# A change to a kernel

A Trainium2 kernel in raw Bass for eight cores. Each change is traced through the code before it is run; then its result is given, and at the end why.

## The inputs

From the reference program:

~~~python
kernel_name = 'mk_vit_tower_d1_tok_img1024_r4_29ede4'
~~~

The reference program's inputs, by name, type and shape, before any split over the cores:

~~~text
x: float32 [32, 3, 256, 256]
L0_tok_scharr: float32 [2, 1, 3, 3]
L0_attn_Wq: float32 [256, 1024]
L0_attn_Wk: float32 [256, 1024]
L0_attn_Wv: float32 [256, 1024]
L0_attn_W_pre_th: float32 [16, 16]
L0_attn_W_post_th: float32 [16, 16]
L0_attn_mem_k: float32 [16, 4, 64]
L0_attn_mem_v: float32 [16, 4, 64]
L0_attn_head_scale_params: float32 [1, 16, 1, 1]
L0_attn_Wg: float32 [256, 1024]
L0_attn_bg: float32 [1024]
L0_attn_Wo: float32 [1024, 256]
L0_ffn_w1: float32 [256, 1024]
L0_ffn_b1: float32 [1024]
L0_ffn_w2: float32 [1024, 256]
L0_ffn_b2: float32 [256]
~~~

## The kernel

This version passes the check below. Parts that the changes do not touch are left out, as marked.

~~~python
from contextlib import ExitStack
import concourse.bass as bass
from concourse import mybir
# ... lines 4 to 9 stand in the diff
NORM_EPS = 1e-12
QK_SCALE = 10.0
TOPK = 64
MASKED = -1e30
# ... lines 14 to 19 stand in the diff
    2: (("cur", "softmax"),),
    3: (("cur", "softmax"), ("first", "first_k_rows", 1)),
    4: (("cur", "softmax"), ("next", "load_x"), ("cur", "v", 0, 1)),
# ... lines 23 to 38 left out
SCHEDULE = {
    0: (("prev", "values", 0, 3), ("cur", "softmax"), ("prev", "values", 3, 4), ("prev", "gate_heads", 0, 3),
        ("prev", "move_h"), ("prev", "gate_heads", 3, 4), ("next", "load_x"), ("cur", "v", 0, 1), ("next", "gray")),
# ... lines 42 to 49 left out
    8: (("prev", "add_project"), ("next", "q", 1, 3), ("cur", "softmax"), ("prev", "norm2"), ("next", "q", 3, 4)),
    9: (("cur", "softmax"), ("next", "k", 0, 1), ("next", "sum_q"), ("next", "root_q", 1, 2)),
    10: (("next", "root_q", 0, 1), ("cur", "softmax"), ("next", "k", 1, 4)),
    11: (("cur", "softmax"), ("next", "sum_k"), ("prev", "xn2_t"), ("next", "root_k", 0, 1)),
    12: (("cur", "softmax"), ("prev", "add_b2"), ("prev", "ffn_up", 0, 1), ("next", "dots1", 0, 8),
        ("next", "root_k", 1, 2), ("next", "dots1", 8, 16)),
    13: (("cur", "softmax"), ("next", "k_rows"), ("next", "dots0", 0, 4), ("prev", "ffn_up", 1, 2),
        ("next", "dots0", 4, 8)),
    14: (("cur", "softmax"), ("prev", "ffn_up", 2, 4)),
    15: (("prev", "ffn_down", 0, 2), ("cur", "softmax"), ("prev", "add_output")),
}
LAST_SCHEDULE = {
    0: (("prev", "values", 0, 1), ("prev", "gate_heads", 0, 1), ("prev", "values", 1, 2),
        ("prev", "gate_heads", 1, 2), ("cur", "softmax"), ("prev", "values", 2, 4), ("cur", "v", 0, 1)),
    1: (("prev", "gate_heads", 2, 3), ("cur", "softmax")),
    2: (("cur", "softmax"), ("prev", "move_h"), ("prev", "gate_heads", 3, 4)),
# ... lines 66 to 68 left out
    6: (("cur", "softmax"), ("prev", "project")),
    7: (("prev", "add_project"), ("cur", "softmax")),
    8: (("cur", "v", 4, 5), ("cur", "softmax")),
    9: (("cur", "softmax"),),
    10: (("cur", "softmax"), ("prev", "norm2")),
    11: (("cur", "gate", 3, 4), ("own", "own_values", 0), ("prev", "xn2_t"), ("prev", "add_b2"), ("cur", "softmax")),
    12: (("cur", "softmax"), ("own", "own_project", 0)),
    13: (("own", "own_norm", 0), ("cur", "softmax"), ("prev", "ffn_up", 0, 4), ("prev", "ffn_down", 0, 1)),
    14: (("cur", "softmax"), ("prev", "ffn_down", 1, 2), ("own", "own_xn_t", 0), ("prev", "add_output"),
        ("own", "own_b2", 0)),
    15: (("own", "own_up", 0), ("own", "own_down", 0), ("cur", "softmax")),
}
OWN_STEPS = ("own_values", "own_project", "own_norm", "own_xn_t", "own_b2", "own_up", "own_down")
FIRST_STEPS = (("first_edges", 0), ("first_moments", 0), ("first_edges", 1), ("first_moments", 1), ("first_norm", 0),
# ... lines 83 to 89 left out
    def __call__(self, sem, events=1):
        self.seen[sem.name] = (sem, self.seen.get(sem.name, (sem, 0))[1] + events)
        return self.seen[sem.name][1]
    def peek(self, sem, events=1):
# ... lines 94 to 99 left out
def vit_layer(nc, x, scharr, Wq, Wk, Wv, W_pre, W_post, mem_k, mem_v, head_scale, Wg, bg, Wo, w1, b1, w2, b2, out):
    B, C, N, D = x.shape
    H, MEM, DH = mem_k.shape
    HD = H * DH
    KT = D // P
    TT = N // P
    FT = HD // P
    WF = w1.shape[1] // P
    J = MEM + N
    R = P // H
    NB = N // R
    NP = NB // 2
    J0 = MEM + P
    I1 = P - R
    REST = J - 2 * P
    assert H * R == P and TT == 2 and KT == 2 and 2 * DH == P and WF == FT == 8 and 0 < REST <= R
    def cols(b):
        return MEM + R * (b + 1)
    ORDER = [p for n in range(NP // 2) for p in (NP - 1 - n, n)]
    LAST_ORDER = ORDER[:5] + [6, 4, 7, 2, 5, 3, 9, 11, 8, 10, 12]
    assert NP == 16 and sorted(LAST_ORDER) == sorted(ORDER)
    FIRST_ORDER = [2, 6, 4, 3, 0, 5, 1, 15, 13, 14, 11, 12, 9, 10, 8, 7]
    assert sorted(FIRST_ORDER) == sorted(ORDER) and FIRST_ORDER[-1] == ORDER[-1] and LAST_ORDER[:AHEAD + 2] == ORDER[:AHEAD + 2]
    def later(s, n, order):
        return ((s + n) % NP, order if s + n < NP else ORDER)
    def before(s, order):
        return (s - 1, order) if s else (NP - 1, ORDER)
    def new_tile(s, order):
        return all((p < NP // 2) != (order[s] < NP // 2) for p in order[:s])
# ... lines 129 to 134 stand in the diff
            return "all", 0, 0
        drop = n - TOPK
        low = drop // 8 + 1
        return ("low", low, drop % 8) if low < 8 else ("top", TOPK // 8, 7)
    with ExitStack() as ctx:
        def sb(name, shape):
            return ctx.enter_context(nc.sbuf_tensor(name, shape, F32))
        def sem(name):
            return ctx.enter_context(nc.semaphore(name))
# ... lines 144 to 153 left out
        post_mix = sb("post_mix", [P, P])
        table_warm = sb("table_warm", [P, 1])
        future = sb("future", [P, R])
        half_sel = sb("half_sel", [P, 2])
        power = sb("power", [P, 1])
        x_in = sb("x_in", [P, C, TT, D])
# ... lines 160 to 165 left out
        xn = sb("xn", [P, TT, D])
# ... lines 167 to 177 left out
        scores = sb("scores", [P, 4, 2, J])
        probs = sb("probs", [P, 2, 2, J])
        work = sb("work", [P, 2, J])
        mix_n = sb("mix_n", [P, 2, 2, P])
# ... lines 182 to 184 left out
        stats = sb("stats", [P, TT, 6])
        mv = sb("mv", [P, 2, TT, 2])
        rstd = sb("rstd", [P, 2, TT])
# ... lines 188 to 204 stand in the diff
        roots = {"q": root_q, "k": root_k}
        v_rest = edge_hi[0:REST, :]
        pt_rest = edge_lo[0:REST].rearrange("p a b c -> p (a b c)")[:, 0:H * R].rearrange("p (h r) -> p h r", h=H)
        banks = [ctx.enter_context(nc.psum_tensor(f"bank{i}", [P, 512], F32)) for i in range(4)]
        score_ps = [ctx.enter_context(nc.psum_tensor(f"score_ps{i}", [P, 512], F32)) for i in range(2)]
        pt_ps = [ctx.enter_context(nc.psum_tensor(f"pt_ps{i}", [P, 512], F32)) for i in range(2)]
# ... lines 211 to 222 left out
        gray_halo = sem("gray_halo")
        const_pe = sem("const_pe")
        const_act = sem("const_act")
# ... lines 226 to 235 stand in the diff
        first_x_here = sem("first_x_here")
        first_gray = sem("first_gray")
        x_here = sem("x_here")
# ... lines 239 to 265 left out
        by_row_here = [sem(f"by_row_here{i}") for i in range(2)]
        by_row_scaled = [sem(f"by_row_scaled{i}") for i in range(2)]
        by_row_free = [sem(f"by_row_free{i}") for i in range(2)]
# ... lines 269 to 276 stand in the diff
        pt_full = [sem(f"pt_full{k}") for k in range(2)]
        pt_free = [sem(f"pt_free{k}") for k in range(2)]
        block = ctx.enter_context(nc.Block())
        ONE_BANK = ("project", "xn_t", "xn2_t", "sum_q", "sum_k", "k_rows", "own_project", "own_xn_t", "own_down")
        TWO_BANKS = ("first_edges", "own_values", "own_up")
        CHUNKS = ("values", "v", "gate", "edges", "q", "k", "dots1", "dots0", "ffn_up")
        HALF_BANK = ("first_q", "first_k")
        TILE_BANK = ("mem_k", "first_xn_t", "first_sum_q", "first_sum_k", "first_k_rows")
        def units(whose, step, *part):
            if step in ONE_BANK or step == "ffn_down" and part[0] == 0:
                return [step]
            if step in TWO_BANKS:
                return [f"{step}.{n}" if whose == "own" else f"{step}.{part[0]}.{n}" for n in range(2)]
# ... lines 290 to 294 left out
        def rotate(steps, among=(0, 1, 2, 3)):
            names = [u for step in steps for u in units(*step)]
            return {u: among[n % len(among)] for n, u in enumerate(names)}
# ... lines 298 to 304 left out
        def run(eng, settle, prologue, background, core, after=None):
# ... lines 306 to 334 left out
        def _(sp):
            tally = Tally(sp)
            def prologue():
# ... lines 338 to 365 left out
                for dst, src in ((wg_sb, Wg), (w1_sb, w1)):
                    sp.dma_start(dst[:], src.rearrange("(k p) n -> p k n", p=P)).then_inc(loaded_pe, 16)
                sp.dma_start(w2_sb[:], w2.rearrange("(k p) n -> p k n", p=P)).then_inc(loaded_pe, 16)
            def regroup(s, order):
# ... lines 370 to 375 left out
                for k in range(2):
                    b = 2 * p + k
                    src = dots0 if b < NB // 2 else dots1
                    i0 = R * (b % (NB // 2))
                    sp.dma_start(by_row[:, r, k, 0:n], src[i0:i0 + R, :, 0:n]).then_inc(by_row_here[r], 16)
# ... lines 381 to 398 left out
        def _(pool):
            tally = Tally(pool)
            def chain(ins):
                ins.then_inc(pool_step, 1)
# ... lines 403 to 436 left out
            def constants():
# ... lines 438 to 451 left out
                for e in range(2):
                    chain(pool.tensor_scalar(dots0[mem, 0, DH * e:DH * e + DH], dots1[mem, 5 + e, 0:DH], total[mem, 0, 1:2], 1.0,
                                             ALU.mult, ALU.mult))
                pool.sem_inc(const_pe, 1)
                pool.sem_inc(const_act, 1)
            def normalise_prepare(w, t0=0, t1=TT):
                pool.wait_ge(mv_ready, tally(mv_ready, t1 - t0))
                rs, sh = rstd[:, w, t0:t1], shift[:, w, t0:t1]
                chain(pool.tensor_scalar(rs, mv[:, w, t0:t1, 1], LN_EPS, 1.0, ALU.add, ALU.mult))
                chain(pool.tensor_tensor(rs, rs, power[:].to_broadcast([P, t1 - t0]), ALU.pow))
                chain(pool.tensor_tensor(sh, mv[:, w, t0:t1, 0], rs, ALU.mult))
                chain(pool.tensor_scalar(sh, sh, -1.0, 1.0, ALU.mult, ALU.mult))
                pool.sem_inc(rstd_ready, 1)
            def inverse_root(norms):
                chain(pool.tensor_scalar(norms, norms, NORM_EPS * NORM_EPS, 1.0, ALU.max, ALU.mult))
                chain(pool.tensor_tensor(norms, norms, power[:].to_broadcast([P, H]), ALU.pow))
            def spread_root(t):
                inverse_root(root_k[:, t])
                chain(pool.tensor_scalar(k_spread[:, t].rearrange("p (r h) -> p r h", h=H),
                                         root_k[:, t].unsqueeze(1).to_broadcast([P, R, H]), 1.0, 1.0, ALU.mult, ALU.mult))
            def mask_future(s, order):
                pool.wait_ge(scores_copied, tally(scores_copied))
# ... lines 474 to 480 stand in the diff
                if s == 0 or order is FIRST_ORDER and new_tile(s, order):
                    pool.wait_ge(k_rows_ready, tally(k_rows_ready))
                pool.wait_ge(by_row_here[r], tally(by_row_here[r], 32))
                keys = by_row[:, r, :, MEM:n]
                ins = pool.tensor_tensor(keys, keys, k_rows[:, 0:n - MEM].unsqueeze(1).to_broadcast([P, 2, n - MEM]), ALU.mult)
                if s < NP - 1:
                    ins.then_inc(by_row_scaled[r], 1)
                    return
                chain(ins)
                pool.sem_inc(by_row_scaled[r], 1)
                pool.sem_inc(k_rows_free, 1)
            def core(s, order, first, last):
                if s is None:
                    scale_rows(0, order)
                    for n in range(AHEAD):
                        scale_rows(n + 1, order)
                        mask_future(n, order)
                    return
                if s + AHEAD < NP or not last:
# ... lines 500 to 505 stand in the diff
                    rs = rstd[:, 0, lo:lo + 1]
                    chain(pool.tensor_scalar(rs, mv[:, 0, lo, 1:2], LN_EPS, 1.0, ALU.add, ALU.mult))
                    chain(pool.tensor_tensor(rs, rs, power[:], ALU.pow))
                    pool.sem_inc(rstd_tile, 1)
                if step == "own_norm" and lo == 0:
# ... lines 511 to 519 left out
                if step == "scale_wo":
                    pool.wait_ge(loaded_wo, tally(loaded_wo, 16))
                    for f in range(FT):
                        chain(pool.tensor_scalar(wo_sb[:, f, :], wo_sb[:, f, :], head_scale_in[:, f:f + 1], 0.5, ALU.mult, ALU.mult))
                if step == "own_b2":
                    pool.wait_ge(xn2_done, tally(xn2_done))
                    chain(pool.tensor_tensor(h_new[:, lo], h_new[:, lo], b2_sb[:], ALU.add))
# ... lines 527 to 563 left out
        def _(pe):
# ... lines 565 to 587 left out
            def score_products(s, order):
# ... lines 589 to 592 left out
                for at, ks, n in score_parts(p):
                    mm = pe.matmul(score_ps[r][:, at:at + len(ks) * n], pre_mix[:], by_row[:, r, ks[0]:ks[-1] + 1, 0:n],
                                   start=True, stop=True)
                mm.then_inc(score_full[r], 1)
            def post_products(s, order):
                for k in range(2):
                    b = 2 * order[s] + k
                    n = cols(b)
                    pe.wait_ge(mix_ready, tally(mix_ready))
                    pe.wait_ge(pt_free[k], tally(pt_free[k]))
                    tiles = [(j, min(j + P, n)) for j in range(0, n, P)]
                    for t, (j0, j1) in enumerate(tiles):
                        last_mm = pe.matmul(pt_ps[k][0:j1 - j0, P * t:P * t + P], probs[:, s % 2, k, j0:j1], mix_n[:, s % 2, k, :],
                                            start=True, stop=True)
                    last_mm.then_inc(pt_full[k], 1)
            def core(s, order, first, last):
                if s is None:
                    for n in range(AHEAD):
# ... lines 611 to 617 stand in the diff
                if lo == 0:
                    for k in range(2):
                        pe.wait_ge(pt_free[k], tally.peek(pt_free[k]))
                    pe.wait_ge(mem_v_here, tally(mem_v_here, 16))
                for g in range(lo, hi):
                    u = f"values.{g}"
                    ps = take_bank(u)
                    for f in (2 * g, 2 * g + 1):
                        for n, (vals, pt, i0) in enumerate(((v_sb[:, 0], pt0, 0), (v_sb[:, 1], pt1, I1), (v_rest, pt_rest, N - R))):
# ... lines 627 to 631 left out
            def project():
# ... lines 633 to 635 left out
                for t in range(TT):
# ... lines 637 to 649 left out
            def sums_of_squares(u, of, tiles):
                ps = take_bank(u)
                for t in tiles:
                    for f in range(FT):
                        at = H * t + 2 * f
# ... lines 655 to 695 left out
            def background(step, i, lo=0, hi=1):
# ... lines 697 to 708 left out
                if step == "own_up":
                    copied("own_xn_t")
                    for n, full_sem in enumerate((pe_act, pe_dve)):
# ... lines 712 to 768 left out
                if step == "ffn_down":
# ... lines 770 to 778 left out
                    if hi == TT:
                        mm.then_inc(pe_dve[BANK["ffn_down"]], 1)
# ... lines 781 to 826 left out
                if step == "first_k_rows":
                    pe.wait_ge(k_root_ready, tally(k_root_ready))
                    u = f"{step}.{lo}"
                    pe.transpose(take_bank(u)[:, 0:P], k_spread[:, lo, :], ident[:]).then_inc(pe_act[BANK[u]], 1)
                if step == "k_rows":
                    pe.wait_ge(k_root_ready, tally(k_root_ready))
                    ps = take_bank(step)
                    for t in range(TT):
                        mm = pe.transpose(ps[:, P * t:P * t + P], k_spread[:, t, :], ident[:])
                    mm.then_inc(pe_act[BANK[step]], 1)
                if step == "dots0":
                    for u in range(lo, hi):
                        copied(f"first_k.0.{u // 4}" if i is None else f"k.{u // 2}")
                        h = 4 * (u // 2) + u % 2
                        dots(f"first_dots0.{u}" if i is None else f"dots0.{u}", 0, [h, h + 2], J0)
            run(pe, tally.settle, prologue, background, core, lambda: post_products(NP - 1, LAST_ORDER))
        @block.scalar
        def _(act):
            tally = Tally(act)
            at = {}
# ... lines 847 to 849 left out
            def both(ins, u, ready):
                ins.then_inc(act_step, 1)
                act.wait_ge(act_step, tally(act_step))
                act.sem_inc(bank_free[BANK[u]], 1)
                act.sem_inc(ready, 1)
            def free(ins, u):
                ins.then_inc(bank_free[BANK[u]], 1)
# ... lines 857 to 863 stand in the diff
                act.activation(table_warm[:], table_warm[:], ACT.Exp)
            def constants():
                act.wait_ge(const_act, tally(const_act))
                ps = full("mem_k.0")
                for e in range(2):
                    rows = slice(DH * e, DH * e + DH)
                    src = ps[rows, 0:H * MEM].rearrange("p (f e m) -> p f e m", e=2, m=MEM)[:, :, e, :]
# ... lines 871 to 900 stand in the diff
                    n = cols(b)
                    act.wait_ge(pt_full[k], tally(pt_full[k]))
                    for t, j0 in enumerate(range(0, n, P)):
                        m = min(P, n - j0)
                        src = pt_ps[k][0:m, P * t:P * t + P].rearrange("p (r h) -> p h r", h=H)
                        dst = (pt0[0:m, :, R * b:R * b + R], pt1[0:m, :, R * b - I1:R * b - I1 + R] if b >= NB // 2 - 1 else None,
                               pt_rest)[t]
                        ins = act.copy(dst, src)
                    ins.then_inc(pt_free[k], 1)
            def core(s, order, first, last):
# ... lines 911 to 923 stand in the diff
                act.wait_ge(rstd_ready, tally(rstd_ready))
                for t in range(TT):
                    act.activation(xn[:, t], src[:, t], ACT.Identity, bias=shift[:, w, t:t + 1], scale=rstd[:, w, t:t + 1]
                                   ).then_inc(xn_ready, 1)
            def background(step, i, lo=0, hi=1):
                if step == "own_norm" and lo == 0:
                    act.wait_ge(rstd_ready, tally(rstd_ready))
                    act.activation(xn[:, lo], h_new[:, lo], ACT.Identity, bias=shift[:, 0, lo:lo + 1], scale=rstd[:, 0, lo:lo + 1]
# ... lines 932 to 934 left out
                if step == "first_edges":
                    for k, dst in enumerate((h_new, h_mid)):
                        u = f"{step}.{lo}.{k}"
                        ins = act.activation(dst[:, lo], full(u)[:, 0:D], ACT.Abs, scale=0.5)
                        both(ins, u, abs_ready) if k == 1 else free(ins, u)
                if step == "first_xn_t":
                    u = f"{step}.{lo}"
                    free(act.copy(xn_t[:, :, MEM + P * lo:MEM + P * lo + P], full(u)[:, 0:KT * P].rearrange("p (c n) -> p c n", c=KT)), u)
                if step in ("first_q", "first_k"):
                    toks = slice(P * lo, P * lo + P)
                    fs = slice(FT // 2 * hi, FT // 2 * (hi + 1))
                    dst = q_t if step == "first_q" else k_t[:, :, MEM:J]
                    u = f"{step}.{lo}.{hi}"
                    ps = full(u)[:].rearrange("p (f n) -> p f n", n=P)
                    act.copy(dst[:, fs, toks], ps)
                    free(act.activation(squares[step[-1]][:, fs, toks], ps, ACT.Square), u)
                if step in ("first_sum_q", "first_sum_k"):
                    u = f"{step}.{lo}"
                    both(act.copy(roots[step[-1]][:, lo], full(u)[:, H * lo:H * lo + H]), u, sums_ready)
                if step == "first_k_rows":
                    u = f"{step}.{lo}"
                    both(act.copy(k_rows[:, P * lo:P * lo + P], full(u)[:, 0:P]), u, k_rows_ready)
                if step == "own_xn_t":
                    ps = full(step)
                    both(act.copy(xn_t[:, :, P * lo:P * lo + P], ps[:, 0:KT * P].rearrange("p (c n) -> p c n", c=KT)), step, xn2_done)
                if step == "own_up":
                    u = "own_up.0"
                    ps = full(u)
                    for f in range(WF // 2):
                        ins = act.activation(q_t[:, f, P * lo:P * lo + P], ps[:, P * f:P * f + P], ACT.Relu, bias=b1_sb[:, f:f + 1])
                    free(ins, u)
                if step == "load_x":
# ... lines 967 to 975 stand in the diff
                    for h in range(lo, hi):
                        u = f"first_dots1.{h}" if i is None else f"dots1.{h}"
                        ps = full(u)
                        ins = act.mul(dots1[:, h, :], ps[:, 0:J], root_q[:, 1, h:h + 1])
                        both(ins, u, dots_ready) if h == H - 1 else free(ins, u)
                if step == "dots0":
                    for n in range(lo, hi):
                        u = f"first_dots0.{n}" if i is None else f"dots0.{n}"
                        ps = full(u)
                        h = 4 * (n // 2) + n % 2
                        for e in range(2):
                            ins = act.mul(dots0[:, h + 2 * e, :], ps[:, J0 * e:J0 * e + J0], root_q[:, 0, h + 2 * e:h + 2 * e + 1])
                        both(ins, u, dots_ready) if n == 7 else free(ins, u)
                if step == "k_rows":
                    ps = full(step)
                    act.wait_ge(k_rows_free, tally(k_rows_free))
                    both(act.copy(k_rows[:], ps[:, 0:N]), step, k_rows_ready)
                if step == "v":
                    for n in range(lo, hi):
# ... lines 995 to 997 left out
                        if n == 4:
                            for g in range(4):
                                ins = act.copy(v_rest[:, HD // 4 * g:HD // 4 * (g + 1)], ps[32 * g:32 * g + REST, 0:HD // 4])
                            free(ins, u)
                            continue
                        ins = act.copy(v_sb[:, jt, 512 * half:512 * half + 512], ps[:])
# ... lines 1004 to 1006 left out
                        ins.then_inc(act_step, 1)
# ... lines 1008 to 1011 left out
                if step == "gate":
                    for n in range(lo, hi):
                        u = f"gate.{n}"
                        ps = full(u)
                        for e in range(2):
                            f = 2 * n + e
                            ins = act.activation(gate_t[:, f, :], ps[:, N * e:N * e + N], ACT.Tanh,
                                                 bias=half_bg[:, f:f + 1], scale=0.5)
# ... lines 1020 to 1027 left out
                if step == "edges":
                    if lo == 0:
                        act.wait_ge(h_kept, tally(h_kept))
                    for k, dst in ((0, h_new[:]), (1, abs_v))[lo:hi]:
                        u = f"edges.{k}"
                        ps = full(u)
                        ins = act.activation(dst, halves(ps), ACT.Abs, scale=0.5)
                        both(ins, u, abs_ready) if k == 1 else free(ins, u)
                if step == "ffn_up":
                    for n in range(lo, hi):
                        u = f"ffn_up.{n}"
                        ps = full(u)
                        for e in range(2):
                            f = 2 * n + e
                            ins = act.activation(wide[:, f, :], ps[:, N * e:N * e + N], ACT.Relu, bias=b1_sb[:, f:f + 1])
# ... lines 1043 to 1047 left out
                if step in ("q", "k"):
                    dst = q_t if step == "q" else k_t[:, :, MEM:J]
# ... lines 1050 to 1058 left out
            act.wait_ge(out_stored, tally(out_stored, 16 * (1 + TT)))
        @block.vector
        def _(dve):
# ... lines 1062 to 1065 left out
            def make_first_gray():
                dve.wait_ge(first_x_here, tally(first_x_here, 16))
                inner = gray[:, :, 1:D + 1]
                dve.tensor_scalar(inner, x_in[:, 0], GRAY[0], None, ALU.mult).then_inc(dve_step, 1)
# ... lines 1070 to 1077 left out
            def prologue():
                dve.wait_ge(loaded_filters, tally(loaded_filters, 16))
                dve.wait_ge(taps_ready, tally(taps_ready))
                for k in range(2):
                    for dy in range(3):
                        for dx in range(3):
                            tap = dots1[:, 3, 9 * k + 3 * dy + dx:9 * k + 3 * dy + dx + 1]
                            band = bands[:, k, dx, :]
                            if dy == 0:
                                ins = dve.tensor_scalar(band, dots1[:, dy, 0:P], tap, None, ALU.mult)
                            else:
                                ins = dve.scalar_tensor_tensor(out=band, in0=dots1[:, dy, 0:P], scalar=tap, in1=band,
                                                               op0=ALU.mult, op1=ALU.add)
                            ins.then_inc(dve_step, 1)
# ... lines 1092 to 1099 left out
            def memory_norms():
                dve.wait_ge(const_dve, tally(const_dve))
                mem = slice(0, H * MEM)
                dve.scalar_tensor_tensor(out=dots0[mem, 1, 0:DH], in0=dots1[mem, 5, 0:DH], scalar=1.0,
                                         in1=dots1[mem, 5, 0:DH], op0=ALU.mult, op1=ALU.mult,
                                         accum_out=total[mem, 0, 0:1]).then_inc(mv_ready, 1)
            def views(s, order):
                p = order[s]
                return ([plan(2 * p + k) for k in range(2)],
# ... lines 1109 to 1179 stand in the diff
                for t in range(TT):
                    dve.wait_ge(dve_step, tally(dve_step))
                    dve.bn_aggr(mv[:, w, t, :], stats[:, t, :]).then_inc(mv_ready, 1)
            def gate_heads(lo, hi):
                for g in range(lo, hi):
                    u = f"values.{g}"
                    ps = full(u)
                    fs = slice(2 * g, 2 * g + 2)
                    if g == 0:
                        dve.wait_ge(gates_ready, tally(gates_ready))
                    dve.scalar_tensor_tensor(out=heads_t[:, fs, :], in0=gate_t[:, fs, :], scalar=1.0,
                                             in1=ps[:].rearrange("p (f n) -> p f n", n=N), op0=ALU.add, op1=ALU.mult
                                             ).then_inc(bank_free[BANK[u]], 1)
            def background(step, i, lo=0, hi=1):
                own = slice(P * lo, P * lo + P)
                if hurried(step, lo):
                    dve.wait_ge(rstd_tile, tally(rstd_tile))
                    dve.tensor_scalar(xn[:, lo], h_new[:, lo], mv[:, 0, lo, 0:1], rstd[:, 0, lo:lo + 1], ALU.subtract, ALU.mult
# ... lines 1198 to 1208 left out
                if step == "own_project":
# ... lines 1210 to 1212 left out
                    dve.tensor_tensor(h_new[:, lo], h_cur[:, lo], ps[:, 0:D], ALU.add).then_inc(dve_step, 1)
# ... lines 1214 to 1218 left out
                if step == "own_up":
                    u = "own_up.1"
                    ps = full(u)
                    for f in range(WF // 2):
                        at = WF // 2 + f
                        ins = dve.tensor_scalar(q_t[:, at, own], ps[:, P * f:P * f + P], b1_sb[:, at:at + 1], 0.0, ALU.add, ALU.max)
                    ins.then_inc(bank_free[BANK[u]], 1)
                if step == "own_down":
                    ps = full(step)
                    dve.wait_ge(own_mid_ready, tally(own_mid_ready))
                    dve.tensor_tensor(h_new[:, lo], h_new[:, lo], ps[:, 0:D], ALU.add).then_inc(dve_step, 1)
# ... lines 1230 to 1234 left out
                if step == "add_project":
                    ps = full("project")
                    dve.wait_ge(h_moved, tally(h_moved))
                    dve.tensor_tensor(h_mid[:], h_mid[:], ps[:].rearrange("p (t d) -> p t d", t=TT), ALU.add).then_inc(dve_step, 1)
# ... lines 1239 to 1244 left out
                if step == "first_moments":
                    dve.wait_ge(abs_ready, tally(abs_ready))
                    dve.tensor_tensor(h_new[:, lo], h_new[:, lo], h_mid[:, lo], ALU.add).then_inc(dve_step, 1)
# ... lines 1248 to 1268 left out
def kernel(**inputs):
# ... lines 1270 to 1274 left out
    images, _, rows, width = inputs["x"].shape
# ... lines 1276 to 1292 left out
~~~

## The check

Each version is built for the chip and then run in the instruction-level simulator with its race detector on. The run must end, and the outputs must be finite and agree with the reference within bounds. A version can fail by a data race, a semaphore race, a deadlock, NaN or inf, wrong values, a read of memory that it has not written, or a refusal by the build. The simulator fills memory that was never written with NaN and refuses most reads of bytes that still belong to an earlier tile. The race detector takes semaphore waits and drains, with what follows from them, as order. Queue order serves between TensorE's matmuls and transposes, except in the row-tile case below; on another engine it does not order a compute instruction's write after an earlier compute instruction's read, whatever the distance. It also counts as data races, when nothing orders them, two engines on one PSUM bank and 32-partition quadrant, reads included; two matmuls from different row tiles of one tiling mode into one bank and quadrant; and two Pool instructions in which different Q7 cores both read or both write the same 16 partitions, the cores being counted from each operand's start partition. A wait on an engine's compute instruction covers its earlier compute instructions. Most reads of SBUF or PSUM bytes last written under another tensor's name are refused, padding included.

## Change 1, to the kernel above

~~~diff
--- before.py
+++ after.py
@@ -4,6 +4,7 @@
 F32 = mybir.dt.float32
 ALU = mybir.AluOpType
 ACT = mybir.ActivationFunctionType
+AXIS = mybir.AxisListType
 P = 128
 GRAY = (0.2989, 0.587, 0.114)
 LN_EPS = 1e-5
@@ -14,6 +15,8 @@
 AHEAD = 2
 WARM_UP = 10
 TAKEN = -3e38
+LOWEST = -3e38
+STEEP = 2.0 ** 90
 FIRST_SCHEDULE = {
     0: (("cur", "softmax"), ("first", "first_sum_k", 1), ("first", "dots1", 8, 16)),
     1: (("cur", "softmax"),),
@@ -129,6 +132,16 @@
     def score_parts(p):
         n = cols(2 * p + 1)
         return [(0, (0, 1), n)] if 2 * n <= 512 else [(0, (0,), n - R), (n - R, (1,), n)]
+    def rounds(p):
+        return max(plan(2 * p + k)[1] for k in range(2))
+    def negated(p):
+        return any(plan(2 * p + k)[0] == "low" for k in range(2))
+    def mix_slot(s, order):
+        return s + 1 if s + 1 < NP and rounds(order[s + 1]) < 2 else s
+    def mixed_in(s, order):
+        return [n for n in (s - 1, s) if n >= 0 and mix_slot(n, order) == s]
+    def mixed_before(s, order):
+        return [(n, order) for n in mixed_in(s - 1, order)] if s else [(NP - 1, ORDER)]
     def plan(b):
         n = cols(b)
         if n <= TOPK:
@@ -188,17 +201,18 @@
         shift = sb("shift", [P, 2, TT])
         root_q = sb("root_q", [P, TT, H])
         root_k = sb("root_k", [P, TT, H])
-        k_spread = sb("k_spread", [P, TT, P])
         k_rows = sb("k_rows", [P, N])
-        top8 = sb("top8", [P, 2, 2, 8])
-        cut8 = sb("cut8", [P, 2, 8])
-        neg_max = sb("neg_max", [P, 2, 2])
+        top8 = sb("top8", [P, 4, 2, 8])
+        cut8 = sb("cut8", [P, 4, 2, 8])
+        neg_max = sb("neg_max", [P, 4, 2])
+        cut_bias = sb("cut_bias", [P, 4, 2])
         total = sb("total", [P, 2, 2])
         inv_total = sb("inv_total", [P, 2, 2])
         halo = edge_hi[32:35, 0:TT * D].rearrange("p (t d) -> p t d", t=TT)
         halo_w = edge_lo[32:35]
         warm = probs[:, 0].rearrange("p k j -> p (k j)")[:, 0:D]
         abs_v = wide[:, 0:2, :]
+        k_spread = x_in[:, 0, :, 0:P]
         squares = {"q": wide, "k": heads_t}
         mix_in = dots1[:, 7, 0:2 * H].rearrange("p (n h) -> p n h", h=H)
         head_scale_in = xn2_t[:, 0, 0:FT]
@@ -226,10 +240,11 @@
         const_dve = sem("const_dve")
         pool_step = sem("pool_step")
         act_step = sem("act_step")
+        below_ready = sem("below_ready")
+        kept_ready = sem("kept_ready")
         dve_step = sem("dve_step")
         block_step = [sem(f"block_step{k}") for k in range(2)]
         max_step = [sem(f"max_step{k}") for k in range(2)]
-        sum_step = sem("sum_step")
         pe_act = [sem(f"bank{i}_full_for_act") for i in range(4)]
         pe_dve = [sem(f"bank{i}_full_for_dve") for i in range(4)]
         bank_free = [sem(f"bank{i}_free") for i in range(4)]
@@ -269,8 +284,8 @@
         score_full = [sem(f"score_full{r}") for r in range(2)]
         score_free = [sem(f"score_free{k}") for k in range(2)]
         scores_ready = sem("scores_ready")
-        scores_free = sem("scores_free")
-        max_ready = sem("max_ready")
+        all_ready = sem("all_ready")
+        cut_ready = sem("cut_ready")
         exp_ready = sem("exp_ready")
         inv_ready = sem("inv_ready")
         mix_ready = sem("mix_ready")
@@ -474,7 +489,22 @@
                 for k in range(2):
                     n = cols(2 * order[s] + k)
                     own = scores[:, s % 4, k, n - R:n]
-                    pool.tensor_tensor(own, own, future[:], ALU.add).then_inc(scores_ready, 1)
+                    pool.tensor_tensor(own, own, future[:], ALU.subtract if negated(order[s]) else ALU.add).then_inc(scores_ready, 1)
+            def drop(s, order):
+                for k in range(2):
+                    kind = plan(2 * order[s] + k)[0]
+                    if kind == "all":
+                        continue
+                    n = cols(2 * order[s] + k)
+                    pool.wait_ge(below_ready, tally(below_ready))
+                    below = probs[:, s % 2, k, 0:n]
+                    pool.tensor_tensor(below, scores[:, s % 4, k, 0:n], below, ALU.add if kind == "low" else ALU.subtract
+                                       ).then_inc(kept_ready, 1)
+            def normalise_mix(s):
+                pool.wait_ge(inv_ready, tally(inv_ready))
+                for k in range(2):
+                    pool.tensor_scalar(mix_n[:, s % 2, k, :], post_mix[:], inv_total[:, s % 2, k:k + 1], 1.0, ALU.mult, ALU.mult
+                                       ).then_inc(mix_ready, 1)
             def scale_rows(s, order):
                 r = s % 2
                 n = cols(2 * order[s] + 1)
@@ -500,6 +530,9 @@
                     mask_future(*later(s, AHEAD, order))
                 if s + AHEAD + 1 < NP or not last:
                     scale_rows(*later(s, AHEAD + 1, order))
+                drop(s, order)
+                for n in mixed_in(s, order):
+                    normalise_mix(n)
             def background(step, i, lo=0, hi=1):
                 if hurried(step, lo):
                     pool.wait_ge(mv_ready, tally(mv_ready))
@@ -611,7 +644,8 @@
                         score_products(n, order)
                     return
                 if not (s == 0 and first):
-                    post_products(*before(s, order))
+                    for n in mixed_before(s, order):
+                        post_products(*n)
                 if s + AHEAD < NP or not last:
                     score_products(*later(s, AHEAD, order))
             def values(lo, hi):
@@ -857,7 +891,6 @@
             def halves(ps):
                 return ps[:].rearrange("p (e n) -> p e n", e=2)
             def prologue():
-                act.sem_inc(scores_free, 4)
                 act.sem_inc(out_stored, 16)
                 act.dma_start(x_in[:], x[0].rearrange("c (t p) d -> p c t d", p=P)).then_inc(first_x_here, 16)
                 act.wait_ge(table_ready, tally(table_ready))
@@ -871,30 +904,38 @@
                     ins = act.copy(k_t[rows, :, 0:MEM], src)
                 free(ins, "mem_k.0")
             def copy_scores(s, order):
-                act.wait_ge(scores_free, tally(scores_free))
                 r = s % 2
+                sign = -1.0 if negated(order[s]) else 1.0
                 act.wait_ge(score_full[r], tally(score_full[r]))
                 for at, ks, n in score_parts(order[s]):
-                    ins = act.copy(scores[:, s % 4, ks[0]:ks[-1] + 1, 0:n],
-                                   score_ps[r][:, at:at + len(ks) * n].rearrange("p (k n) -> p k n", n=n))
+                    ins = act.mul(scores[:, s % 4, ks[0]:ks[-1] + 1, 0:n],
+                                  score_ps[r][:, at:at + len(ks) * n].rearrange("p (k n) -> p k n", n=n), sign)
                 ins.then_inc(act_step, 1)
                 act.wait_ge(act_step, tally(act_step))
                 act.sem_inc(score_free[r], 1)
                 act.sem_inc(scores_copied, 1)
                 act.sem_inc(by_row_free[r], 1)
             def exponentials(s, order):
-                act.wait_ge(max_ready, tally(max_ready))
-                for k in range(2):
-                    b = 2 * order[s] + k
-                    n = cols(b)
-                    kind = plan(b)[0]
-                    act.activation(probs[:, s % 2, k, 0:n], scores[:, s % 4, k, 0:n], ACT.Exp,
-                                   bias=neg_max[:, s % 2, k:k + 1], scale=-1.0 if kind == "low" else 1.0,
-                                   accum_out=total[:, s % 2, k:k + 1] if kind == "all" else None).then_inc(exp_ready, 1)
-            def normalise_mix(s, order):
-                act.wait_ge(inv_ready, tally(inv_ready))
-                for k in range(2):
-                    act.mul(mix_n[:, s % 2, k, :], post_mix[:], inv_total[:, s % 2, k:k + 1]).then_inc(mix_ready, 1)
+                p = order[s]
+                kinds = [plan(2 * p + k) for k in range(2)]
+                sign = -1.0 if negated(p) else 1.0
+                views = [(scores[:, s % 4, k, 0:cols(2 * p + k)], probs[:, s % 2, k, 0:cols(2 * p + k)]) for k in range(2)]
+                whole = sum(kind == "all" for kind, _, _ in kinds)
+                if whole:
+                    act.wait_ge(all_ready, tally(all_ready, whole))
+                if whole < 2:
+                    act.wait_ge(cut_ready, tally(cut_ready))
+                for k, (src, dst) in enumerate(views):
+                    kind = kinds[k][0]
+                    if kind != "all":
+                        act.activation(dst, src, ACT.Relu, bias=cut_bias[:, s % 4, k:k + 1],
+                                       scale=STEEP if kind == "low" else -STEEP).then_inc(below_ready, 1)
+                for k, (src, dst) in enumerate(views):
+                    kind = kinds[k][0]
+                    if kind != "all":
+                        act.wait_ge(kept_ready, tally(kept_ready))
+                    act.activation(dst, src if kind == "all" else dst, ACT.Exp, bias=neg_max[:, s % 4, k:k + 1], scale=sign,
+                                   accum_out=total[:, s % 2, k:k + 1]).then_inc(exp_ready, 1)
             def copy_probs(s, order):
                 for k in range(2):
                     b = 2 * order[s] + k
@@ -911,13 +952,13 @@
                 if s is None:
                     for n in range(AHEAD):
                         copy_scores(n, order)
-                    exponentials(0, order)
                     return
                 if not (s == 0 and first):
-                    copy_probs(*before(s, order))
+                    for n in mixed_before(s, order):
+                        copy_probs(*n)
                 if s + AHEAD < NP or not last:
                     copy_scores(*later(s, AHEAD, order))
-                at["slot"], at["order"], at["more"] = s, order, s + 1 < NP or not last
+                at["slot"], at["order"] = s, order
                 if s == NP - 1:
                     tally.settle(*pt_full)
             def normalise(w, src):
@@ -967,9 +1008,7 @@
                     act.wait_ge(x_used, tally(x_used))
                     act.dma_start(x_in[:], x[i + 1].rearrange("c (t p) d -> p c t d", p=P)).then_inc(x_here, 16)
                 if step == "softmax":
-                    normalise_mix(at["slot"], at["order"])
-                    if at["more"]:
-                        exponentials(*later(at["slot"], 1, at["order"]))
+                    exponentials(at["slot"], at["order"])
                 if step in ("dots1", "dots0") and lo == 0:
                     act.wait_ge(q_root_ready, tally(q_root_ready))
                 if step == "dots1":
@@ -1109,71 +1148,76 @@
                         [scores[:, s % 4, k, 0:cols(2 * p + k)] for k in range(2)],
                         [work[:, k, 0:cols(2 * p + k)] for k in range(2)])
             def find_max(s, order):
+                plans, src, _ = views(s, order)
                 dve.wait_ge(scores_ready, tally(scores_ready, 2))
-                for k, src in enumerate(views(s, order)[1]):
-                    dve.max(top8[:, s % 2, k, :], src).then_inc(max_step[k], 1)
-            def give_max(s, order):
-                plans, src, _ = views(s, order)
                 for k in range(2):
-                    dve.wait_ge(max_step[k], tally(max_step[k]))
-                    if plans[k][0] == "low":
-                        dve.tensor_scalar(src[k], src[k], -1.0, None, ALU.mult).then_inc(max_step[k], 1)
-                for k in range(2):
-                    if plans[k][0] == "low":
-                        dve.wait_ge(max_step[k], tally(max_step[k]))
-                dve.tensor_scalar(neg_max[:, s % 2, :], top8[:, s % 2, :, 0], -1.0, None, ALU.mult).then_inc(max_ready, 1)
+                    if plans[k][0] == "top":
+                        dve.max(top8[:, s % 4, k, :], src[k]).then_inc(max_step[k], 1)
+                    elif negated(order[s]):
+                        dve.tensor_reduce(neg_max[:, s % 4, k:k + 1], src[k], AXIS.X, ALU.min
+                                          ).then_inc(max_step[k] if plans[k][0] == "low" else all_ready, 1)
+                    else:
+                        dve.tensor_reduce(neg_max[:, s % 4, k:k + 1], src[k], AXIS.X, ALU.max, negate=True).then_inc(all_ready, 1)
             def start_cut(s, order):
                 plans, src, wrk = views(s, order)
                 for k in range(2):
                     if plans[k][0] == "low":
-                        dve.max(cut8[:, k, :], src[k]).then_inc(block_step[k], 1)
+                        dve.max(cut8[:, s % 4, k, :], src[k]).then_inc(block_step[k], 1)
                     elif plans[k][0] == "top":
-                        dve.match_replace(wrk[k], top8[:, s % 2, k, :], src[k], TAKEN).then_inc(block_step[k], 1)
-            def find_cut(s, order):
+                        dve.wait_ge(max_step[k], tally(max_step[k]))
+                        dve.match_replace(wrk[k], top8[:, s % 4, k, :], src[k], TAKEN).then_inc(block_step[k], 1)
+            def find_cut(s, order, at_round, then):
                 plans, src, wrk = views(s, order)
                 for r in range(1, 8):
+                    if r == at_round:
+                        then()
                     for k in range(2):
                         if r < plans[k][1] and not (r == 1 and plans[k][0] == "top"):
                             dve.wait_ge(block_step[k], tally(block_step[k]))
-                            dve.match_replace(wrk[k], cut8[:, k, :], src[k] if r == 1 else wrk[k], TAKEN
+                            dve.match_replace(wrk[k], cut8[:, s % 4, k, :], src[k] if r == 1 else wrk[k], TAKEN
                                               ).then_inc(block_step[k], 1)
                     for k in range(2):
                         if r < plans[k][1]:
                             dve.wait_ge(block_step[k], tally(block_step[k]))
-                            dve.max(cut8[:, k, :], wrk[k]).then_inc(block_step[k], 1)
-            def cut_and_sum(s, order):
-                p = order[s]
+                            dve.max(cut8[:, s % 4, k, :], wrk[k]).then_inc(block_step[k], 1)
+            def give_cut(s, order):
+                plans = views(s, order)[0]
+                cut = [k for k in range(2) if plans[k][0] != "all"]
+                if not cut:
+                    return
+                kind, _, at = plans[cut[-1]]
+                assert all(plans[k][0] == kind and plans[k][2] == at for k in cut)
+                ks = slice(cut[0], 2)
+                for k in cut:
+                    dve.wait_ge(block_step[k], tally(block_step[k]))
+                    if kind == "low":
+                        dve.wait_ge(max_step[k], tally(max_step[k]))
+                if kind == "top":
+                    dve.tensor_scalar(neg_max[:, s % 4, ks], top8[:, s % 4, ks, 0], -1.0, None, ALU.mult)
+                dve.tensor_scalar(cut_bias[:, s % 4, ks], cut8[:, s % 4, ks, at], -STEEP if kind == "low" else STEEP, LOWEST,
+                                  ALU.mult, ALU.max).then_inc(cut_ready, 1)
+            def give_inverse(s):
                 dve.wait_ge(exp_ready, tally(exp_ready, 2))
-                for k in range(2):
-                    kind, rounds, at = plan(2 * p + k)
-                    n = cols(2 * p + k)
-                    if kind == "all":
-                        continue
-                    dve.wait_ge(block_step[k], tally(block_step[k]))
-                    pr = probs[:, s % 2, k, 0:n]
-                    dve.scalar_tensor_tensor(out=pr, in0=scores[:, s % 4, k, 0:n], scalar=cut8[:, k, at:at + 1], in1=pr,
-                                             op0=ALU.is_ge if kind == "top" else ALU.is_le, op1=ALU.mult,
-                                             accum_out=total[:, s % 2, k:k + 1]).then_inc(sum_step, 1)
-            def give_inverse(s, order):
-                summed = [k for k in range(2) if plan(2 * order[s] + k)[0] != "all"]
-                if summed:
-                    dve.wait_ge(sum_step, tally(sum_step, len(summed)))
                 dve.reciprocal(inv_total[:, s % 2, :], total[:, s % 2, :]).then_inc(inv_ready, 1)
-                dve.sem_inc(scores_free, 1)
             def core(s, order, first, last):
                 new = (0, order) if s is None else later(s, 1, order)
                 more = s is None or s + 1 < NP or not last
+                given = [] if s is None else mixed_in(s, order)
+                def give_inverses():
+                    for n in given:
+                        give_inverse(n)
                 if more:
                     find_max(*new)
                 if s is not None:
-                    cut_and_sum(s, order)
-                if more:
-                    give_max(*new)
-                    start_cut(*new)
-                if s is not None:
-                    give_inverse(s, order)
-                if more:
-                    find_cut(*new)
+                    give_cut(s, order)
+                if not more:
+                    give_inverses()
+                    return
+                start_cut(*new)
+                mid = min(4, rounds(new[1][new[0]]) - 1)
+                find_cut(*new, mid, give_inverses)
+                if mid < 1:
+                    give_inverses()
             def moments(w, src):
                 for t in range(TT):
                     dve.bn_stats(stats[:, t, :], src[:, t]).then_inc(dve_step, 1)
~~~

### Trace

**Step 1. The hunks in order.**
- New names `AXIS`, `LOWEST`, `STEEP`.
- New helpers `rounds`, `negated`, `mix_slot`, `mixed_in`, `mixed_before`.
- `k_spread` becomes a view of `x_in`. `top8`, `cut8`, `neg_max` and the new `cut_bias` get four slots.
- Semaphores: `below_ready`, `kept_ready`, `all_ready`, `cut_ready` come in; `sum_step`, `scores_free`, `max_ready` go.
- Pool: `mask_future` may subtract; `drop` and `normalise_mix` join `core`.
- PE: `post_products` follows `mixed_before`.
- ACT: `copy_scores` may negate. `exponentials` does Relu, waits for Pool, then Exp. The "softmax" step now serves slot s instead of s + 1.
- DVE: max, cut and inverse are rebuilt; the masking multiply is gone.

**Step 2. Plans and the assert in `give_cut`.** H·R = 128, FT = 8 and DH = 64 give H = 16, R = 8, NB = 32. `score_parts` for pair 15 needs 2(256 + MEM) − 8 ≤ 512, so MEM ≤ 4. Then b ≤ 6 is "all", b = 7..13 is "low" with b − 6 rounds, and b ≥ 14 is "top" with 8. `at` is MEM for low and 7 for top. Pair 3 is (all, low), pair 6 is low twice, pair 7 is top twice. No pair mixes low with top, so the assert holds.

**Step 3. Arithmetic.** For low pairs the scores are negated and masked entries become +1e30. Is the cut element kept? STEEP is a power of two, so STEEP·x − STEEP·cut is exactly 0 at x = cut and Relu leaves it. Masked entries overflow to +inf. `drop` adds (low) or subtracts (top), and Exp sees −inf, which the Trainium skill's ScalarE page maps to 0 for exp. A masked cut would make the bias −inf, but `LOWEST` clamps it to −3e38, so no inf − inf arises. The infinities stay in `probs` before Exp. Whether the run objects to such an intermediate is not shown.

**Step 4. Slot reuse without `scores_free`.** ACT at slot s writes `scores[(s+2)%4]`, last used by slot s − 2. By then `copy_probs` has covered s − 2, since `mixed_in` delays a slot by at most one. Its `pt_full` follows `mix_ready`, which follows `inv_ready`, which follows `exp_ready` of s − 2. Pool's and DVE's reads precede those in the same chain. The same chain covers `probs`, `total`, `inv_total` and `mix_n` at s%2, and `neg_max` and `cut_bias` at s%4. No race shows.

**Step 5. DVE counters.** A low block of one round gives one `block_step` increment and one wait in `give_cut`. A top block gives one from `start_cut`, one at r = 1, then two per round; each is waited once. `max_step` is waited in `start_cut` for top and in `give_cut` for low. "all" blocks go to `all_ready`, which ACT waits with `whole`. The counts agree.

**Step 6. `k_spread` inside `x_in`.** Could `load_x` overwrite it before the transposes read it? In `FIRST_SCHEDULE`, `first_k_rows` 1 stands in slot 3 and `load_x` in slot 4. ACT's `first_k_rows` waits for the PE bank before it issues the DMA. Later images put `k_rows` in slot 13 and `load_x` in the following slot 0. Pool's write follows the gray read through the data chain of edges, k and sums. The view keeps the name `x_in`. Space shrinks: 1024 bytes go and under 400 come.

**Step 7. Waiting order inside a slot.** ACT's `core` sets `at["slot"]`, which the "softmax" step reads, so `core(s)` runs before the background steps of slot s. Pool's `core(s)` now holds `drop(s, order)` with `pool.wait_ge(below_ready, tally(below_ready))`. Only ACT's `exponentials(s)` raises `below_ready`, and that runs at the "softmax" position of slot s. So a Pool background step of slot s can start only after ACT's softmax of slot s, when the pair has a cut block. DVE's `core(s)` likewise waits `exp_ready` of slot s when s is in `mixed_in(s)`. Before the change Pool's core had no such wait, and the exponentials of s were issued in slot s − 1. Does any step listed before "softmax" make ACT wait for Pool or DVE background work of the same slot?

**Step 8. The schedules, by that question.**
- `SCHEDULE` 8: `add_project`, then q 1..3, then softmax. ACT needs PE's q products. Which bank they take depends on lines left out; nothing printed forces the project bank.
- `SCHEDULE` 10: `root_q` is Pool work, but ACT waits `q_root_ready` only at `dots1` and `dots0`.
- `SCHEDULE` 15: `ffn_down` before softmax is PE work.
- `LAST_SCHEDULE` 0, 1, 7: `gate_heads` and `add_project` are DVE work without a printed ACT wait.
- `LAST_SCHEDULE` 13: `("own", "own_norm", 0), ("cur", "softmax"), ...`. This one has an ACT part ahead of softmax.

**Step 9. `LAST_SCHEDULE` 13 by hand.** LAST_ORDER is 15, 0, 14, 1, 13, 6, 4, 7, 2, 5, 3, 9, 11, 8, 10, 12, so slot 13 is pair 8. Its blocks 16 and 17 are both top, and `drop(13)` waits twice on `below_ready`.

ACT in slot 13: core, then `own_norm` with lo = 0: `act.wait_ge(rstd_ready, tally(rstd_ready))`. Then softmax, that is `exponentials(13)`, which would raise `below_ready`.

Pool in slot 13: core first, so `drop(13)` blocks on `below_ready`. Its `own_norm` branch, `if step == "own_norm" and lo == 0:`, comes after. The printed increment of `rstd_ready` is `pool.sem_inc(rstd_ready, 1)` in `normalise_prepare`, on Pool.

ACT waits for Pool's `own_norm`, Pool waits for ACT's Relu, and the Relu stands behind ACT's wait. ACT's queue is strict FIFO by the Trainium skill's PSUM page, so nothing passes the wait.

**Step 10. Can the wait be met early?** `tally` counts one event per call, and the earlier `norm2` of slot 10 has its own ACT wait in `normalise`, so its increment is already counted. The body of Pool's `own_norm` branch and the text of `run` are left out. The branch's condition matches ACT's exactly and no other printed code raises `rstd_ready`. A `run` with the core after the steps would contradict `at["slot"]`.

**Step 11. Weighing.** Values, slots and counters close on the printed lines. The unclosed fault is the cycle in the last image's slot 13, which no schedule avoids if `run` does core first. It would stop the run before any output comparison. The residual doubt is the left-out text of `run`. Forecast: a deadlock between ACT and Pool.

Verdict before the run: it deadlocks (chance of passing: 19 in 100).

### Result

The version produced NaN or inf.

~~~text
NonfiniteError: dt.float32@scores_set+520:[[2080, 128], [1, 108]]_scaled_and_biased has 448 nonfinite elements, 3.2407407407407405%
~~~

## Trying a fix

Step 3 found it. With MEM = 4, +520 and 108 columns are slot 1, pair 6, block 12; 448 is 28 future pairs times 16 heads. The run rejects 1e30 · 2^90 before Relu. `STEEP` set it off; below 3.4e8 both signs stay finite.

~~~diff
--- before.py
+++ after.py
@@ -17,5 +17,5 @@
 TAKEN = -3e38
 LOWEST = -3e38
-STEEP = 2.0 ** 90
+STEEP = 2.0 ** 27
 FIRST_SCHEDULE = {
     0: (("cur", "softmax"), ("first", "first_sum_k", 1), ("first", "dots1", 8, 16)),
~~~

A masked score times 2^27 is 1.34e38, finite in Relu, in `drop` and before Exp; the power of two keeps the cut at exactly zero. A score within about 1e-7 under the cut may keep some weight, a near tie that should stay within bounds. No count or space changes. The larger risk is the cycle of step 9, in the last image's slot 13, which the first fault could have hidden and which rests on the left-out `run`. Chance of passing: 60 in 100.

The patched version deadlocked.

~~~text
DeadlockException: Deadlock detected!
simulate(): machine quiescent with 56 timeline(s) still parked — deadlock:
  core 0 I-204: parked on SemWait { wait: SyncWait { sync_type: semaphore, id: 156, ant_name: Some("dots_ready"), wait_mode: sem_ge_imm, wait_value: Some(2), wait_reg: None }, receive_overhead_ns: 0 }
  core 0 I-2246: parked on DeviceAcquire { device: Engine { engine: PE, component: WAIT_STAGE }, role: OTHER, parts: DeviceParts { mask: 65535, mode: 0 } }
  core 0 I-2246: parked on SemWait { wait: SyncWait { sync_type: semaphore, id: 134, ant_name: Some("bank1_free"), wait_mode: sem_ge_imm, wait_value: Some(13), wait_reg: None }, receive_overhead_ns: 29 }
  core 0 I-2247: parked on DeviceAcquire { device: Engine { engine: PE, component: WAIT_STAGE }, role: OTHER, parts: DeviceParts { mask: 65535, mode: 0 } }
[cut]
~~~

### A second try, on top of the first

The first fault is gone; a deadlock it hid now shows. The cut message parks one wait on `dots_ready` 2 and one PE wait on `bank1_free` 13, likely a non-last image's slot 13, before its `dots0` ends. There Pool's `core(13)` calls `scale_rows` for the next image's slot 0, which waits `k_rows_ready`. ACT raises that in `k_rows`, behind softmax 13, whose Exp waits `kept_ready`. `drop(13)` raises it, but change 1 put `drop` after `scale_rows`. `drop` has to come first; Pool is the place, since the first image's slot 13 is not printed. The same slip is step 9's cycle: ACT's `own_norm` waits for Pool's background ahead of softmax, while Pool's core waits for that softmax. Softmax has to lead there.

~~~diff
--- before.py
+++ after.py
@@ -77,5 +77,5 @@
     11: (("cur", "gate", 3, 4), ("own", "own_values", 0), ("prev", "xn2_t"), ("prev", "add_b2"), ("cur", "softmax")),
     12: (("cur", "softmax"), ("own", "own_project", 0)),
-    13: (("own", "own_norm", 0), ("cur", "softmax"), ("prev", "ffn_up", 0, 4), ("prev", "ffn_down", 0, 1)),
+    13: (("cur", "softmax"), ("own", "own_norm", 0), ("prev", "ffn_up", 0, 4), ("prev", "ffn_down", 0, 1)),
     14: (("cur", "softmax"), ("prev", "ffn_down", 1, 2), ("own", "own_xn_t", 0), ("prev", "add_output"),
         ("own", "own_b2", 0)),
@@ -529,7 +529,7 @@
                 if s + AHEAD < NP or not last:
                     mask_future(*later(s, AHEAD, order))
+                drop(s, order)
                 if s + AHEAD + 1 < NP or not last:
                     scale_rows(*later(s, AHEAD + 1, order))
-                drop(s, order)
                 for n in mixed_in(s, order):
                     normalise_mix(n)
~~~

ACT's softmax of slot s needs only scores and scaled rows that Pool supplied in slot s − 1 or in `mask_future` ahead of `drop`, so the earlier `drop` closes no new cycle. Softmax 13 then completes and `k_rows` follows. In the last image only ACT's order changes. No count or space changes. The risks are a like wait in an unprinted schedule slot, a bank shared by `project` and q in slot 8, and values not yet compared. Chance of passing: 66 in 100.

The patched version passed the check.

The run confirms that the three edits together end and agree with the reference; it was not run on a chip. They cure the overflow and the slot 13 cycle. No run tested the `own_norm` swap alone, and which image stopped stays a reading. "needs only scores and scaled rows" omits `kept_ready` from `drop(s)`. "In the last image only ACT's order changes" is false as well: `drop` now precedes `scale_rows` in Pool's `core` of that image too. Given up are cut sharpness and Pool's scaling ahead of ACT's Relu. A smaller `MASKED` would also bound the product.

## Why change 1 failed

The check's "NaN or inf" decides the first fault: it applies to an instruction's scaled and biased input, not only to the outputs. Before the change ACT took masked scores only through Exp, with a scale of 1 or −1. On a chip the ScalarE page gives Exp of −inf as 0, which would suit the design. What Relu does with such an input there is unsettled.

The second fault is the check's deadlock. Two in-order queues stop when each has its wait ahead of the increment that the other waits for. Before the change Pool's `core` waited for nothing that ACT's softmax of the same slot raises, and that softmax took only `inv_ready` and `max_ready`, both from DVE. So `k_rows` could always follow it. The new handshake through `below_ready` and `kept_ready` ties Pool's core to the softmax position, so that every wait before either end joins the chain.

The trace in hindsight. Step 3 had the overflow: "Masked entries overflow to +inf." It left open whether the run objects, yet step 11 wrote that values close. `LOWEST` clamps only `cut_bias`, never the scaled score.

Step 11 also ranked without asking which fault comes first. A low pair stands in slot 1 of the first image, while the cycle of step 9 belongs to the last image. Its words "which no schedule avoids" are false: the patched version puts `("cur", "softmax")` before `("own", "own_norm", 0)`. No run reached that cycle unmended, so it stays likely.

Steps 7 and 8 asked only what stands before softmax on ACT. They did not ask what stands before `drop` inside Pool's own `core`, where `scale_rows` waits for `k_rows_ready`. That is most likely the cycle which the first try's run met; the printed part of its message shows neither Pool's wait nor ACT's. The recounted plans, pair 8 at slot 13 and the space figures (1024 bytes gone, 368 added) hold.

To carry over. When a change scales a masked score by a steep constant, multiply the mask by the scale and compare with fp32's largest value at that instruction's own input; a check that rejects inf on the way does not care that a later Exp would return 0. When it also adds a handshake between two engines, list every wait ahead of each end on both queues, the core's own waits included.
